# A change to a kernel

A Trainium2 kernel in raw Bass. Each change is traced through the code before it is run; then its result is given, and at the end why.

## The inputs

From the reference program:

~~~python
kernel_name = 'mk_macaron_d2_jaxref_r8_5182d2'
~~~

The reference program's inputs, by name, type and shape:

~~~text
L0_attn_hidden_states: float32 [2, 1024, 256]
L0_attn_Wq: float32 [256, 256]
L0_attn_Wk: float32 [256, 256]
L0_attn_Wv: float32 [256, 256]
L0_attn_Wo: float32 [256, 256]
L0_ffn_proj1: float32 [1024, 256]
L0_ffn_proj1_bias: float32 [1024]
L0_ffn_proj2: float32 [256, 1024]
L0_ffn_proj2_bias: float32 [256]
L0_ffn_gate_w: float32 [256, 8]
L1_attn_Wq: float32 [2048, 256]
L1_attn_Wk: float32 [512, 256]
L1_attn_Wv: float32 [512, 256]
L1_attn_Wo: float32 [256, 2048]
L1_attn_bo: float32 [256]
L1_ffn_W1: float32 [6, 1024, 256]
L1_ffn_B1: float32 [6, 1024]
L1_ffn_W2: float32 [6, 256, 1024]
L1_ffn_B2: float32 [6, 256]
L1_ffn_LN_G: float32 [5, 256]
L1_ffn_LN_B: float32 [5, 256]
~~~

## The kernel

This version passes the check below. Parts that the changes do not touch are left out, as marked.

~~~python
from contextlib import ExitStack
import concourse.bass as bass
import numpy as np
from concourse import mybir
from concourse.alu_op_type import AluOpType as ALU
PART = 128
BATCH, SEQ, DIM = 2, 1024, 256
TOKENS = BATCH * SEQ
HIDDEN = 1024
BLOCKS = 6
CHUNK = 512
CHUNKS = TOKENS // CHUNK
TILES = TOKENS // PART
TPC = CHUNK // PART
KD = DIM // PART
HT = HIDDEN // PART
EPS = 1e-5
HEADS = 16
HD0 = DIM // HEADS
HD1 = 128
KV1 = 4
GROUP = 4
GROUPS = BATCH * HEADS // GROUP
QT = SEQ // PART
# ... lines 25 to 35 left out
HROW = PART // 2
VW = HD0 + 1
V_W = 4 * KD * DIM
P_STEPS = 3
# ... lines 40 to 46 stand in the diff
PRE = (0, 1, 3)
def build(nc, a):
    f32, f32r, i32, bf16 = mybir.dt.float32, mybir.dt.float32r, mybir.dt.int32, mybir.dt.bfloat16
    ACT = mybir.ActivationFunctionType
    AX = mybir.AxisListType
    ctx = ExitStack()
    with ctx:
        def sb(name, shape, dt=f32, stack=ctx):
            return stack.enter_context(nc.sbuf_tensor(name, shape, dt))
        def sem(name):
            return ctx.enter_context(nc.semaphore(name))
        x = sb("x", [PART, TILES, DIM])
        xT = sb("xT", [PART, 2, KD, TOKENS], f32r)
# ... lines 60 to 63 left out
        rows = sb("rows", [PART, 1 + 2 * BLOCKS, DIM])
# ... lines 65 to 87 left out
        att = ExitStack()
# ... lines 89 to 92 left out
        v_sb = sb("v_sb", [PART, 2, QT, HD1], f32r, att)
        w_o1 = sb("w_o1", [PART, 2, GROUP * DIM], f32r, att)
        p_lo = sb("p_lo", [PART, P_AT(4)], f32, att)
        p_hi = sb("p_hi", [PART, P_AT(8) - P_AT(4)], f32, att)
        pT = sb("pT", [PART, 2, PT_SLOTS, CHUNK], f32r, att)
# ... lines 98 to 127 stand in the diff
        y_ps = ps[:, YPS:YPS + 2, :].rearrange("p b (t e) -> p (b t) e", e=DIM)
        in_loaded = sem("in_loaded")
        lnb_loaded = sem("lnb_loaded")
        tab_ready = sem("tab_ready")
# ... lines 132 to 139 left out
        mm2_done = sem("mm2_done")
# ... lines 141 to 146 left out
        aff_done = sem("aff_done")
        xTh_done = sem("xTh_done")
        xT_ready = sem("xT_ready")
# ... lines 150 to 154 left out
        att_tab = sem("att_tab")
        ident_ready = sem("ident_ready")
        a_loaded = sem("a_loaded")
        a_high = sem("a_high")
        a_low = sem("a_low")
        proj_ready = sem("proj_ready")
        rope_term = sem("rope_term")
        rope_taken = sem("rope_taken")
        rope_sum = sem("rope_sum")
        rope_high = sem("rope_high")
        rope_low = sem("rope_low")
        v_ready = sem("v_ready")
        v_taken = sem("v_taken")
        v_ones = sem("v_ones")
        k_ones = sem("k_ones")
# ... lines 170 to 194 left out
        rope_stored = [sem(f"rope_stored_{s}") for s in range(2)]
# ... lines 196 to 200 left out
        def phase(k):
            p = Phase()
            p.k, p.blocks, p.l1 = k, FFN_BLOCKS[k], FFN_BLOCKS[k] > 1
            p.g0, p.n0 = CHUNKS * sum(FFN_BLOCKS[:k]), sum(FFN_BLOCKS[:k])
            p.pre = k in PRE
            p.s0 = p.g0 + CHUNKS * sum(j in PRE for j in range(k + 1))
            p.entries = sum(j in PRE for j in range(k + 1))
            p.norms0 = p.s0 - (CHUNKS - 1) * p.entries
            if k == 3:
                p.s0, p.norms0 = p.s0 - EARLY, p.norms0 + 1
            p.tab = 1 if p.l1 else 0
            p.xb0 = CHUNKS * BLOCKS if k == 3 else 0
            p.last = "final" if k == 3 else "last"
            return p
# ... lines 215 to 237 left out
        def tail(p):
            return (p.g0 + CHUNKS * p.blocks - 1, p.s0 + CHUNKS * p.blocks - 1, CHUNKS - 1,
                    p.blocks - 1, (p.n0 + p.blocks - 1) % 2, p.last)
        def positive(v):
            return not isinstance(v, int) or v > 0
        def wait(e, semaphore, v):
            if positive(v):
                e.wait_ge(semaphore, v)
# ... lines 246 to 252 left out
        def pe_transpose_chunk(pe, s):
            pe.wait_ge(xn_ready, s + 1)
            wait(pe, aff_done, s)
            for k in range(KD):
                for t in range(TPC):
                    last = nc.tensor.transpose(ps[:, TPS + k, t * PART:(t + 1) * PART],
                                               xn[:, t, k * PART:(k + 1) * PART], ident[:])
            last.then_inc(tr_ready, 1)
        def pe_step(pe, p, at, prev):
# ... lines 262 to 268 left out
            def mm1(j):
                wait(pe, gelu_done, HT * g + j + 1 - 4)
                first = True
                for wp, xp in PARTS:
                    for k in range(KD):
# ... lines 274 to 278 left out
                        first = False
# ... lines 280 to 294 left out
        def pe_second(pe, at, j):
            g, s, c, blk, par, kind = at
            pe.wait_ge(low_done, HT * g + j + 1)
            for t in range(TPC):
                if j == 0 and t % 2 == 0:
                    wait(pe, y_free, 2 * g - 1 + t // 2)
                for n, (hp, wp) in enumerate(PARTS):
                    last = nc.tensor.matmul(
                        y_ps[:, t, :], hid[:, hp, j % 4, t * PART:(t + 1) * PART],
                        w[par][:, wp, 1, j * DIM:(j + 1) * DIM],
                        start=j == 0 and n == 0 and t % 2 == 0, stop=j == HT - 1 and n == 2,
                        skip_group_check=True)
                if j == HT - 1 and t == 1:
# ... lines 308 to 314 stand in the diff
            if p.last != "final":
                pe_transpose_chunk(pe, tail(p)[1])
        def act_affine(act, s, c, row):
            wait_apart(act, (tr_ready, s + 1),
                       (xT_ready, s))
            for k in range(KD):
                last = nc.scalar.activation(xTf[:, k, :], ps[:, TPS + k, :], ACT.Identity,
                                            bias=bT[:, bass.ds(row * KD + k, 1)],
                                            scale=gT[:, bass.ds(row * KD + k, 1)])
            last.then_inc(aff_done, 1)
            wait_apart(act, (aff_done, s + 1))
            nc.scalar.activation(xT[:, 0, :, bass.ds(c * CHUNK, CHUNK)], xTf[:], ACT.Copy)\
                .then_inc(xTh_done, 1)
        def act_step(act, p, at, prev):
            g, s, c, blk, par, kind = at
            def gelu(j):
                wait_apart(act, (hid_ready, HT * g + j + 1),
                           (low_done, HT * g + j + 1 - 4))
                nc.scalar.activation(gel[:, j % 4, :], ps[:, HPS + j % 4, :], ACT.Gelu,
                                     bias=b1[:, bass.ds((p.tab + blk) * HT + j, 1)]).then_inc(gelu_done, 1)
            def high(j):
                act.wait_ge(gelu_done, HT * g + j + 1)
                wait(act, mm2_done, HT * g + j + 1 - 4)
                nc.scalar.activation(hid[:, 0, j % 4, :], gel[:, j % 4, :], ACT.Copy).then_inc(round_done, 1)
            for j in range(HT + 1):
                if j < HT:
                    gelu(j)
                if j >= 1:
# ... lines 343 to 348 stand in the diff
                    act_affine(act, prev[1], prev[2], prev[3] + 1 if prev[5] == "inner" else 0)
        NORM_LINKS = 14
        def dve_take(dve, p, at):
            g, s, c, blk, par, kind = at
            tiles = bass.ds(c * TPC, TPC)
            if p.l1:
                dve.wait_ge(xb_ready, p.xb0 + CHUNKS * blk + c + 1)
            for bank in range(2):
                two = slice(2 * bank, 2 * bank + 2)
                if p.l1:
                    add = xb[:, bass.ds(c * TPC + 2 * bank, 2), :]
                else:
                    add = rows[:, B2_0:B2_0 + 1, :].broadcast_to([PART, 2, DIM])
                if bank == 0:
                    dve.wait_ge(y_half, g + 1)
                else:
                    dve.wait_ge(mm2_done, HT * g + HT)
                nc.vector.tensor_tensor(rb[:, two, :], y_ps[:, two, :], add, ALU.add).then_inc(y_free, 1)
            dve.wait_ge(y_free, 2 * g + 2)
            if kind != "inner":
                nc.vector.scalar_tensor_tensor(x[:, tiles, :], rb[:], 0.5, x[:, tiles, :], ALU.mult, ALU.add)\
                    .then_inc(x_updated, 1)
                wait_apart(dve, (x_updated, CHUNKS * p.k + c + 1))
        def dve_norm(dve, s, c, inner, xb_made, before, chunks=1, early=False):
# ... lines 373 to 381 left out
            tiles = TPC * chunks
# ... lines 383 to 417 left out
        def dve_low_input(dve, s, c):
            dve.wait_ge(xTh_done, s + 1)
            chunk = bass.ds(c * CHUNK, CHUNK)
            nc.vector.tensor_tensor(xT[:, 1, :, chunk], xTf[:], xT[:, 0, :, chunk].bitcast(f32),
                                    ALU.subtract).then_inc(xT_ready, 1)
        def dve_step(dve, p, at, prev):
            g, s, c, blk, par, kind = at
            def low(j):
                dve.wait_ge(round_done, HT * g + j + 1)
                nc.vector.tensor_tensor(hid[:, 1, j % 4, :], gel[:, j % 4, :],
                                        hid[:, 0, j % 4, :].bitcast(f32), ALU.subtract).then_inc(low_done, 1)
# ... lines 429 to 433 left out
            if prev is not None and prev[5] != "final":
                parts = dve_norm(dve, prev[1], prev[2], prev[5] == "inner", xb_before(p, prev),
                                 prev[1] - p.s0 + p.norms0)
            for j in range(HT):
                low(j)
                if late and (c == 0 or j == 0):
# ... lines 440 to 445 stand in the diff
                    dve_take(dve, p, prev)
                if 2 <= j < 6:
                    for part in parts[:2 if j >= 4 else 1]:
                        part()
# ... lines 450 to 460 left out
        def dve_entry(dve, p):
# ... lines 462 to 465 left out
            for part in parts[:-CHUNKS]:
                part()
            for c in range(CHUNKS + 1):
                if c < CHUNKS:
                    parts[c - CHUNKS]()
                if c > 0:
# ... lines 472 to 485 stand in the diff
        def pool_residual(pool, c):
            nc.gpsimd.tensor_tensor(xb[:, bass.ds(c * TPC, TPC), :], xn[:], rows[:, B2_1:B2_1 + 1, :]
                                    .broadcast_to([PART, TPC, DIM]), ALU.add).then_inc(xb_ready, 1)
        def pool_xb(pool, s, c, blk, scaled):
            wait_apart(pool, (xn_ready, s + 1))
            tiles = bass.ds(c * TPC, TPC)
            def row(r):
# ... lines 493 to 563 left out
        def in_order(engine, heads, first=0, last=GROUP, closing=None):
# ... lines 565 to 655 left out
        def a1_piece(part, which, h=0, k=0):
# ... lines 657 to 781 left out
        def dve_att(dve, i1):
# ... lines 783 to 791 left out
            def low(h, m):
                q0 = key_tile(m)[2]
# ... lines 794 to 813 left out
            def add_head(h, r):
# ... lines 815 to 818 left out
                for t in range(2):
                    dst = x[:, bass.ds(b * QT + 2 * r + t, 1), :].rearrange("p o e -> p (o e)")
# ... lines 821 to 824 left out
            def early(h, n):
# ... lines 826 to 828 left out
                nc.vector.tensor_tensor(xT[:, 1, k, cols], ps[:, MISC_PS, :], xT[:, 0, k, cols].bitcast(f32),
                                        ALU.subtract).then_inc(misc_free, 1)
# ... lines 831 to 837 left out
        def pool_split_a1(pool, i, first, pieces=range(10)):
            wait_apart(pool, (w1_loaded, 16 * (i + 1)))
            for piece in pieces:
                tile, at = (w_kvq, piece) if piece < 6 else (w_o1, piece - 6)
                cols = slice(at * DIM, (at + 1) * DIM)
                if not first:
                    wait_apart(pool, (misc_ready, A1_MISC * (i - 1) + last_use(piece)))
                nc.gpsimd.tensor_copy(tile[:, 0, cols], a1_raw[:, piece, :]).then_inc(w1_high, 1)
# ... lines 846 to 946 stand in the diff
                    sp.wait_ge(t_ready, T_GROUP * (g - 2))
                b, first = g // GROUP, g % GROUP * GROUP
                for a in range(2):
# ... lines 950 to 956 stand in the diff
                sp.wait_ge(ring_free, RING.index(("N", g)) + 1)
# ... lines 958 to 982 stand in the diff
                load_maxima(g)
                if 1 <= g < GROUPS - 2:
                    load_heads(g + 2)
        TILE_STEPS = [(qc, kt) for qc in range(2) for kt in range(4 * qc + 4)]
        ROW_STEPS = [(3, 0), (2, 0), (1, 0), (0, 0), (7, 1), (6, 1), (5, 1), (4, 1), (4, 0), (5, 0), (6, 0), (7, 0)]
        T_GROUP = 2 * len(TILE_STEPS)
        AHEAD, AV_LAG = 8, 1
        RING_PS = (4, 5, 7)
        AV0_PS = 6
        def plan_a0():
            todo, last_t = [], T_GROUP * GROUPS
            def rows_of(j):
                g, (u, p) = j // T_GROUP, divmod(j % T_GROUP, 2)
                todo.append(("U", g, u, p))
                if j % T_GROUP == T_GROUP - 1:
# ... lines 998 to 1004 stand in the diff
                j = T_GROUP + AHEAD + 2 * i + half
                if j < last_t:
                    rows_of(j)
                elif j == last_t + 1:
                    todo.append(("N", GROUPS - 1))
            for i in range(steps + AV_LAG):
# ... lines 1011 to 1013 left out
                if i >= AV_LAG:
                    g, s = divmod(i - AV_LAG, len(TILE_STEPS))
                    todo.append(("A", g, s))
                    qc, kt = TILE_STEPS[s]
# ... lines 1018 to 1034 left out
        def run_a0(todo):
            for word in PLAN:
                if word[0] in todo:
                    todo[word[0]](*word[1:])
        def tile_step(s):
            qc, kt = TILE_STEPS[s]
            q0 = max(0, kt - 4 * qc) * PART
            return qc, kt, q0, CHUNK - q0, kt >= 4 * qc
        def row_step(u):
            qt, kc = ROW_STEPS[u]
# ... lines 1045 to 1048 left out
        def pe_attend_a0(pe):
            def ring(item):
                n, bank = ring_bank(item)
                wait(pe, ring_free, n - 2)
                return bank
            def causal(a, dst, turned, part):
                rows64 = slice(a * HROW, (a + 1) * HROW)
# ... lines 1056 to 1071 stand in the diff
                        last[a] = causal(a, dst[a][:, width - PART:width], 0, part)
                for a in range(2):
                    last[a].then_inc(ring_ready, 1)
# ... lines 1075 to 1088 stand in the diff
                        last = causal(a, dst[a], 1, part)
                last.then_inc(t_ready, 1)
            def weighted(g, s):
# ... lines 1092 to 1097 stand in the diff
                    mine = slice(32 * h, 32 * h + 32)
# ... lines 1099 to 1105 stand in the diff
                dst = ring(("N", g))
                pe.wait_ge(max_joined, g + 1)
                nc.tensor.transpose(dst[:, 0:PART], nmx[:, g % 2, :], ident[:]).then_inc(ring_ready, 1)
            def turn_context(g, qc):
                dst = ring(("C", g, qc))
# ... lines 1111 to 1115 left out
            def turn_back(b, k, half):
                dst = ring(("E", b, k, half))
                pe.wait_ge(ring_free, RING.index(("C", GROUP * b + GROUP - 1, 1)) + 1)
# ... lines 1119 to 1122 left out
            def output(b, r):
                dst = ring(("O", b, r))
                pe.wait_ge(ring_free, RING.index(("E", b, 1, 1)) + 1)
                pe.wait_ge(a_low, 4)
                first = True
                for t in range(2):
                    tok = slice((2 * r + t) * PART, (2 * r + t + 1) * PART)
                    for cp, wp in PARTS:
                        for k in range(KD):
                            last = nc.tensor.matmul(dst[:, t * DIM:(t + 1) * DIM], ctxT0[:, cp, k, tok],
                                                    w_o[:, wp, k * DIM:(k + 1) * DIM], start=first,
# ... lines 1134 to 1147 stand in the diff
                if g:
                    act.wait_ge(ring_ready, RING.index(("C", g - 1, qc)) + 1)
                nc.scalar.activation(ctx_raw[:, qc, :], ps[:, AV0_PS, :], ACT.Copy).then_inc(ctx_taken, 1)
            def high_maxima(g):
# ... lines 1152 to 1155 left out
                nc.scalar.activation(nmT[:, g % 2, 0, :], src[0:GROUP * QT, 0:PART], ACT.Copy).then_inc(ring_high, 1)
            def high_context(b, k, half):
                n, src = ring_bank(("E", b, k, half))
                act.wait_ge(ring_ready, n + 1)
                if b:
# ... lines 1161 to 1170 stand in the diff
                    dve.wait_ge(ring_ready, n + 1)
                    nc.vector.tensor_reduce(nmx[:, g % 2, at:at + 1], src[:, 0:width], AX.X, ALU.max, negate=True)\
                        .then_inc(ring_free, 1)
            def join_maxima(g):
                dve.wait_ge(ring_free, RING.index(("U", g, len(ROW_STEPS) - 1, 1, 1)) + 1)
# ... lines 1176 to 1178 left out
            def low_maxima(g):
                _, src = ring_bank(("N", g))
                dve.wait_ge(ring_high, BY_BOTH.index(("N", g)) + 1)
                nc.vector.tensor_tensor(nmT[:, g % 2, 1, :], src[0:GROUP * QT, 0:PART],
                                        nmT[:, g % 2, 0, :].bitcast(f32), ALU.subtract).then_inc(ring_free, 1)
            def normalise(g, qc):
# ... lines 1185 to 1187 left out
                if (g, qc) != (0, 0):
                    dve.wait_ge(ring_free, RING.index(("C", g - 1 + qc, 1 - qc)) + 1)
# ... lines 1190 to 1198 left out
            def low_context(b, k, half):
                _, src = ring_bank(("E", b, k, half))
                cols = slice(half * CHUNK, (half + 1) * CHUNK)
                dve.wait_ge(ring_high, BY_BOTH.index(("E", b, k, half)) + 1)
                nc.vector.tensor_tensor(ctxT0[:, 1, k, cols], src, ctxT0[:, 0, k, cols].bitcast(f32), ALU.subtract)\
                    .then_inc(ring_free, 1)
            def output(b, r):
                n, src = ring_bank(("O", b, r))
                dst = x[:, b * QT + 2 * r:b * QT + 2 * r + 2, :]
# ... lines 1208 to 1215 stand in the diff
        ATT_BEFORE = {1: 0, 3: 1}
        def x_ready(e, k):
            if k == 0:
                e.wait_ge(in_loaded, 16 * N_IN)
# ... lines 1220 to 1232 left out
        def _(sp):
            for t in range(CHUNKS):
                tiles = slice(t * TPC, (t + 1) * TPC)
                sp.dma_start(x[:, tiles, :], a["x"].rearrange("(t p) e -> p t e", p=PART)[:, tiles, :])\
                    .then_inc(in_loaded, 16)
            sp.dma_start(ident[:], a["ident"]).then_inc(in_loaded, 16)
            sp.dma_start(b1[:], a["b1"]).then_inc(in_loaded, 16)
            sp.dma_start(gT[:, KD:], a["gT"]).then_inc(in_loaded, 16)
            sp.dma_start(bT[:, KD:], a["bT"]).then_inc(in_loaded, 16)
            sp.dma_start(rows[:], a["rows"].partition_broadcast(PART)).then_inc(in_loaded, 16)
            sp.dma_start(lnb[:], a["lnb"].partition_broadcast(PART)).then_inc(lnb_loaded, 16)
# ... lines 1244 to 1250 left out
            for k in range(PHASES):
# ... lines 1252 to 1267 left out
                if k == 3:
                    sp.wait_ge(w1_split, 10 * GROUPS)
# ... lines 1270 to 1275 left out
            for c in range(CHUNKS):
                sp.wait_ge(x_updated, CHUNKS * (PHASES - 1) + c + 1)
                sp.dma_start(a["out"].rearrange("(t p) e -> p t e", p=PART)[:, c * TPC:(c + 1) * TPC, :],
                             x[:, c * TPC:(c + 1) * TPC, :]).then_inc(out_stored, 16)
            sp.wait_ge(out_stored, 16 * CHUNKS)
        @block.gpsimd
        def _(pool):
# ... lines 1283 to 1288 left out
            nc.gpsimd.tensor_copy(steps_b[:], steps_raw).then_inc(ident_ready, 1)
            nc.gpsimd.tensor_tensor(rows[:, B2_1 + 1:B2_1 + BLOCKS, :], rows[:, B2_1 + 1:B2_1 + BLOCKS, :],
                                    lnb[:], ALU.add).then_inc(rows_ready, 1)
            pool.wait_ge(rows_ready, 1)
# ... lines 1293 to 1299 stand in the diff
                    pool.wait_ge(mm2_done, HT * p.g0)
                    pool_split_a1(pool, 0, True, range(6, 10))
                    for c in range(CHUNKS):
                        pool.wait_ge(xn_ready, S_ATT[1] - CHUNKS + 1 + c)
                        tiles = slice(c * TPC, (c + 1) * TPC)
                        nc.gpsimd.tensor_tensor(x[:, tiles, :], x[:, tiles, :], rows[:, BO:BO + 1, :]
                                                .broadcast_to([PART, TPC, DIM]), ALU.add).then_inc(bo_added, 1)
# ... lines 1307 to 1320 left out
        @block.scalar
        def _(act):
            act.wait_ge(in_loaded, 16 * N_IN)
            act.wait_ge(tab_ready, 1)
# ... lines 1325 to 1331 stand in the diff
                    act.wait_ge(av_done, 12 * GROUP * GROUPS)
                    entry_high(act, p, (2, 3))
                if p.pre and k != 3:
                    x_ready(act, k)
# ... lines 1336 to 1344 stand in the diff
            dve.wait_ge(ident_ready, 3)
# ... lines 1346 to 1352 stand in the diff
                if p.pre:
                    x_ready(dve, k)
                dve_entry(dve, p)
                walk(p, dve, lambda at, prev: dve_step(dve, p, at, prev))
                dve_tail(dve, p)
        @block.tensor
        def _(pe):
            pe.wait_ge(in_loaded, 16 * N_IN)
            for k in range(PHASES):
# ... lines 1362 to 1368 stand in the diff
                pre_posts(pe, k, lambda p, s, c: pe_transpose_chunk(pe, s))
                walk(p, pe, lambda at, prev: pe_step(pe, p, at, prev))
                pe_tail(pe, p)
def rotation():
# ... lines 1373 to 1379 left out
def layout(d):
# ... lines 1381 to 1387 left out
    def heads(w, swap=False):
# ... lines 1389 to 1393 left out
    row, col, half = np.arange(PART)[:, None] % HROW, np.arange(PART)[None], PART // 2
# ... lines 1395 to 1400 left out
    for n in range(KV1):
        rows = slice(n * HD1, (n + 1) * HD1)
# ... lines 1403 to 1429 left out
~~~

## The check

Each version is built for the chip and then run in the instruction-level simulator with its race detector on. The run must end, and the outputs must be finite and agree with the reference within bounds. A version can fail by a data race, a semaphore race, a deadlock, NaN or inf, wrong values, a read of memory that it has not written, or a refusal by the build. The simulator fills memory that was never written with NaN and refuses most reads of bytes that still belong to an earlier tile.

## Change 1, to the kernel above

~~~diff
--- before.py
+++ after.py
@@ -40,7 +40,6 @@
 STACK = 3 * HD0
 LAG = 3
 V_ROWS = TILES * (HEADS * VW + HD0) + 6 * PART + TPC * GROUP
-SECOND_ROT = 6 * KD * HIDDEN - (V_ROWS + QT * DIM + 2 * CHUNK)
 def P_AT(qt):
     return PART * qt * (qt + 1) // 2
 PARTS = ((1, 0), (0, 1), (0, 0))
@@ -98,30 +97,34 @@
         ctxT = sb("ctxT", [PART, 2, SEQ], f32r, att)
         att.close()
         att = ExitStack()
-        qk_own = sb("qk_own", [PART, 2, 2, SEQ], f32r, att)
+        rot_in = ExitStack()
+        rot = sb("rot", [PART, 4, SEQ], f32, rot_in)
+        rot_in.close()
+        pT0_last = sb("pT0_last", [PART, GROUP, CHUNK], f32, att)
+        ctx_n = sb("ctx_n", [PART, QT, DIM], f32, att)
         v_f = sb("v_f", [PART, TILES, HEADS * VW + HD0], f32, att)
         nmx = sb("nmx", [PART, 2, PART], f32, att)
         nmT = sb("nmT", [GROUP * QT, 2, 2, PART], f32r, att)
         rec = sb("rec", [PART, TPC, GROUP], f32, att)
+        sb("to_second_w", [PART, 4 * KD * HIDDEN - V_ROWS], f32, att)
         w_in = ExitStack()
         w_qkv = sb("w_qkv", [PART, 2, V_W + KD * DIM], f32r, w_in)
-        w_o = sb("w_o", [PART, 2, KD * DIM], f32r, w_in)
         w_in.close()
-        ctx_n = sb("ctx_n", [PART, QT, DIM], f32, att)
+        ctxT0 = sb("ctxT0", [PART, 2, KD, SEQ], f32r, att)
         ctx_raw = sb("ctx_raw", [PART, 2, CHUNK], f32, att)
-        sb("past_w_o", [PART, SECOND_ROT], f32, att)
-        rot_in = ExitStack()
-        rot = sb("rot", [PART, 4, SEQ], f32, rot_in)
-        rot_in.close()
-        ctxT0 = sb("ctxT0", [PART, 2, KD, SEQ], f32r, att)
+        w_o = sb("w_o", [PART, 2, KD * DIM], f32r, att)
+        q_own = sb("q_own", [PART, 2, SEQ], f32r, att)
         turn = ExitStack()
         rope = sb("rope", [PART, 3, 2, CHUNK], f32, turn)
         rope_hl = sb("rope_hl", [PART, 2, 2, CHUNK], f32r, turn)
         turn.close()
-        pT0 = sb("pT0", [PART, P_STEPS, GROUP, CHUNK], f32, att)
+        pT0_first = sb("pT0_first", [PART, P_STEPS - 1, GROUP, CHUNK], f32, att)
+        sb("past_rope", [PART, 2, CHUNK], f32, att)
+        k_own = sb("k_own", [PART, 2, SEQ], f32r, att)
         att.close()
-        QK = [qk_own[:, :, :, :]] \
-            + [xT[:, part, :, :].rearrange("p k (c n) -> p k c n", c=2) for part in range(2)]
+        PT0 = [pT0_first[:, n, :, :] for n in range(P_STEPS - 1)] + [pT0_last[:, :, :]]
+        QK = [(q_own[:, :, :], k_own[:, :, :])] \
+            + [tuple(xT[:, part, :, b * SEQ:(b + 1) * SEQ] for part in range(2)) for b in range(BATCH)]
         qk_dram = nc.dram_tensor("qk_dram", (2, DIM, 2, TOKENS), f32, kind="Internal").ap()
         ps = ctx.enter_context(nc.psum_tensor("ps", [PART, 8, CHUNK], f32))
         HPS, YPS, TPS = 0, 4, 6
@@ -308,7 +311,7 @@
                     last.then_inc(y_half, 1)
             last.then_inc(mm2_done, 1)
         def pe_tail(pe, p):
-            if p.k == 2:
+            if p.k in (0, 2):
                 return
             for j in range(HT - LAG, HT):
                 pe_second(pe, tail(p), j)
@@ -343,6 +346,8 @@
                     high(j - 1)
                 if j == 3 and splits_next(p, kind):
                     act_split(act, p, at)
+                if p.k == 0 and prev is None and 4 <= j < 8:
+                    act_split_a0(act, j - 4)
                 if first_block(p, at) and (c, j) in ((0, HT), (1, 5)):
                     act_affine(act, p.s0 - EARLY + c, EARLY + c, 0)
                 if j == HT and prev is not None and prev[5] != "final":
@@ -440,6 +445,10 @@
                     late.pop(0)()
                 if opening and (c, j) == (1, 5):
                     dve_low_input(dve, p.s0 - 1, EARLY + 1)
+                if p.k == 0 and prev is None and 5 <= j < 8:
+                    dve_split_a0(dve, j - 5)
+                    if j == 7:
+                        dve_split_a0(dve, 3)
                 if j == 4 and splits_next(p, kind):
                     dve_split(dve, p, at)
                 if j == 1 and prev is not None:
@@ -472,14 +481,12 @@
                     dve_low_input(dve, s + c - 1, c - 1)
         def dve_tail(dve, p):
             g, s, c, blk, par, kind = tail(p)
-            if p.k == 2:
+            if p.k in (0, 2):
                 return
             dve_take(dve, p, tail(p))
             if p.last != "final":
                 for part in dve_norm(dve, s, c, False, xb_before(p, tail(p)), s - p.s0 + p.norms0):
                     part()
-                if p.k == 0:
-                    dve_split_a0(dve)
                 dve_low_input(dve, s, c)
         xb_flat = xb[:, :, :].rearrange("p t e -> p (t e)")
         xb_raw = xb_flat.rearrange("p (h n) -> p h n", h=2)
@@ -846,101 +853,60 @@
                 pool.wait_ge(w1_high, 10 * i + piece + 1)
                 nc.gpsimd.tensor_tensor(tile[:, 1, cols], a1_raw[:, piece, :], tile[:, 0, cols].bitcast(f32),
                                         ALU.subtract).then_inc(w1_split, 1)
-        PIECES = [(qk, half) for qk in range(2) for half in range(KD)]
-        N_PIECES = BATCH * CHUNKS // 2 * len(PIECES)
+        PIECES = [(chunk, qk, half) for chunks, halves in (((0, 1), (0,)), ((0, 1), (1,)), ((2, 3), (0, 1)))
+                  for chunk in chunks for half in halves for qk in range(2)]
+        N_PIECES = len(PIECES)
+        V_FROM, U_FROM, U_EACH = 4, 6, 3
         def a0_split(piece):
             if piece == 3:
                 return w_o, slice(0, KD * DIM), slice(V_W + KD * DIM, A0_W)
             cols = (slice(V_W, V_W + KD * DIM), slice(0, 2 * KD * DIM), slice(2 * KD * DIM, V_W))[piece]
             return w_qkv, cols, cols
-        def rope_pieces(e, body):
+        def rope_piece(n):
+            chunk, qk, half = PIECES[n]
+            return chunk * CHUNK, chunk * CHUNK % SEQ, qk, half, n % 2
+        def value_tiles(n):
+            return [t for t in (2 * (n - V_FROM), 2 * (n - V_FROM) + 1) if 0 <= t < TILES]
+        def value_half(t):
+            return ps[:, AV0_PS, t % 2 * DIM:(t % 2 + 1) * DIM]
+        def act_split_a0(act, piece):
+            act.wait_ge(a_loaded, 16)
+            tile, to, of = a0_split(piece)
+            nc.scalar.activation(tile[:, 0, to], xb_flat[:, of], ACT.Copy).then_inc(a_high, 1)
+        def dve_split_a0(dve, piece):
+            tile, to, of = a0_split(piece)
+            dve.wait_ge(a_high, piece + 1)
+            nc.vector.tensor_tensor(tile[:, 1, to], xb_flat[:, of], tile[:, 0, to].bitcast(f32), ALU.subtract)\
+                .then_inc(a_low, 1)
+        def pool_rope_a0(pool):
+            def low_part(n):
+                pool.wait_ge(rope_high, n + 1)
+                nc.gpsimd.tensor_tensor(rope_hl[:, 1, n % 2, :], rope[:, 2, n % 2, :],
+                                        rope_hl[:, 0, n % 2, :].bitcast(f32), ALU.subtract).then_inc(rope_low, 1)
+            def ones(buffer):
+                nc.gpsimd.memset(buffer[1].bitcast(f32), 1.0).then_inc(k_ones, 1)
+            pool.wait_ge(mm2_done, HT * CHUNKS)
             for n in range(N_PIECES):
-                chunk, (qk, half) = n // len(PIECES), PIECES[n % len(PIECES)]
-                body(n, chunk * CHUNK, chunk * CHUNK % SEQ, qk, half, n % 2)
-        def pe_project_a0(pe):
-            pe.wait_ge(xT_ready, S_ATT[0])
-            def piece(n, token, seq, qk, half, slot):
+                pool.wait_ge(rope_taken, n + 1)
                 if n >= 2:
-                    pe.wait_ge(rope_taken, n - 1)
-                for swap in range(2):
-                    pe.wait_ge(a_low, qk + 2)
-                    first = True
-                    for wp, xp in PARTS:
-                        for k in range(KD):
-                            at = ((2 * qk + swap) * KD + k) * DIM + half * PART
-                            last = nc.tensor.matmul(ps[:, 2 * slot + swap, :], w_qkv[:, wp, at:at + PART],
-                                                    xT[:, xp, k, bass.ds(token, CHUNK)], start=first,
-                                                    stop=(wp, xp) == (0, 0) and k == KD - 1)
-                            first = False
-                last.then_inc(proj_ready, 1)
-                values(n)
-            def values(t):
-                wait(pe, v_taken, t - 3)
-                first = True
-                for wp, xp in PARTS:
-                    for k in range(KD):
-                        last = nc.tensor.matmul(ps[:, 4 + t % 4, 0:DIM],
-                                                xT[:, xp, k, t * PART:(t + 1) * PART],
-                                                w_qkv[:, wp, V_W + k * DIM:V_W + (k + 1) * DIM], start=first,
-                                                stop=(wp, xp) == (0, 0) and k == KD - 1)
-                        first = False
-                last.then_inc(v_ready, 1)
-            rope_pieces(pe, piece)
-            pe.wait_ge(v_taken, TILES)
-            pe.wait_ge(rope_taken, N_PIECES)
-        def act_split_a0(act):
-            act.wait_ge(a_loaded, 16)
-            act.wait_ge(mm2_done, HT * CHUNKS)
-            for piece in range(4):
-                tile, to, of = a0_split(piece)
-                nc.scalar.activation(tile[:, 0, to], xb_flat[:, of], ACT.Copy).then_inc(a_high, 1)
-        def dve_split_a0(dve):
-            for piece in range(4):
-                tile, to, of = a0_split(piece)
-                dve.wait_ge(a_high, piece + 1)
-                nc.vector.tensor_tensor(tile[:, 1, to], xb_flat[:, of], tile[:, 0, to].bitcast(f32), ALU.subtract)\
-                    .then_inc(a_low, 1)
-        def act_project_a0(act):
-            def piece(n, token, seq, qk, half, slot):
-                act.wait_ge(v_ready, n + 1)
-                nc.scalar.activation(v_f[:, n, 0:HEADS * VW].rearrange("p (h d) -> p h d", h=HEADS)[:, :, 0:HD0],
-                                     ps[:, 4 + n % 4, 0:DIM].rearrange("p (h d) -> p h d", h=HEADS),
-                                     ACT.Copy).then_inc(v_taken, 1)
-                act.wait_ge(rope_sum, n + 1)
-                if n >= 2:
-                    act.wait_ge(rope_stored[slot], 16 * (n // 2))
-                nc.scalar.activation(rope_hl[:, 0, slot, :], rope[:, 2, slot, :], ACT.Copy)\
-                    .then_inc(rope_high, 1)
-            act.wait_ge(v_ones, 1)
-            rope_pieces(act, piece)
-        def dve_project_a0(dve):
-            def low_part(n):
-                dve.wait_ge(rope_high, n + 1)
-                nc.vector.tensor_tensor(rope_hl[:, 1, n % 2, :], rope[:, 2, n % 2, :],
-                                        rope_hl[:, 0, n % 2, :].bitcast(f32), ALU.subtract).then_inc(rope_low, 1)
-            def piece(n, token, seq, qk, half, slot):
-                dve.wait_ge(proj_ready, n + 1)
-                for term in range(2):
-                    nc.vector.tensor_tensor(rope[:, term, slot, :], ps[:, 2 * slot + term, :],
-                                            rot[:, 2 * qk + term, seq:seq + CHUNK], ALU.mult)\
-                        .then_inc(rope_taken if term else rope_term, 1)
+                    pool.wait_ge(rope_low, n - 1)
+                nc.gpsimd.tensor_tensor(rope[:, 2, n % 2, :], rope[:, 0, n % 2, :], rope[:, 1, n % 2, :],
+                                        ALU.add).then_inc(rope_sum, 1)
                 if n:
                     low_part(n - 1)
-                dve.wait_ge(rope_taken, n + 1)
-                nc.vector.tensor_tensor(rope[:, 2, slot, :], rope[:, 0, slot, :], rope[:, 1, slot, :],
-                                        ALU.add).then_inc(rope_sum, 1)
-            dve.wait_ge(att_tab, 16)
-            rope_pieces(dve, piece)
+                if n == 1:
+                    ones(QK[0])
+                    nc.gpsimd.memset(v_f[:], 1.0).then_inc(v_ones, 1)
+                if n == 2:
+                    nc.gpsimd.memset(nmx[:], 0.0).then_inc(v_ones, 1)
+                if n == 9:
+                    pool.wait_ge(proj_ready, 8)
+                    pool.wait_ge(v_ready, QT)
+                    ones(QK[1])
             low_part(N_PIECES - 1)
-        def pool_ones_a0(pool):
-            pool.wait_ge(mm2_done, HT * CHUNKS)
-            nc.gpsimd.memset(v_f[:], 1.0).then_inc(v_ones, 1)
-            nc.gpsimd.memset(nmx[:], 0.0).then_inc(v_ones, 1)
-            for n, buffer in enumerate(QK):
-                if n == 1:
-                    pool.wait_ge(proj_ready, N_PIECES)
-                    pool.wait_ge(v_ready, TILES)
-                nc.gpsimd.memset(buffer[:, 1, :, :].bitcast(f32), 1.0).then_inc(k_ones, 1)
+            pool.wait_ge(proj_ready, N_PIECES)
+            pool.wait_ge(v_ready, TILES)
+            ones(QK[2])
         def sp_project_a0(sp, load):
             def load_heads(g):
                 if g >= 3:
@@ -950,7 +916,7 @@
                     for qk, parts in enumerate(((0, 0, 1), (0, 1, 0))):
                         for r, part in enumerate(parts):
                             row = a * HROW + r * HD0
-                            sp.dma_start(QK[g % 3][row:row + HD0, qk, :, :].bitcast(f32),
+                            sp.dma_start(QK[g % 3][qk][row:row + HD0, :, :].bitcast(f32),
                                          qk_dram[qk, first * HD0:(first + GROUP) * HD0, part, b * SEQ:(b + 1) * SEQ]
                                          .rearrange("(p a d) n -> a d p n", p=2, a=2)[a]).then_inc(qk_loaded[g % 3], 16)
             def load_maxima(g):
@@ -958,25 +924,27 @@
                 for h in range(GROUP):
                     for part in range(2):
                         row = h % 2 * HROW + STACK + part
-                        sp.dma_start(QK[g % 3][row:row + 1, 0, h // 2, :].rearrange("o (t n) -> o t n", n=PART)
+                        sp.dma_start(QK[g % 3][0][row:row + 1, h // 2, :].rearrange("o (t n) -> o t n", n=PART)
                                      .bitcast(f32),
                                      nmT[h * QT:(h + 1) * QT, g % 2, part, :].bitcast(f32))\
                             .then_inc(mx_loaded[g % 3], 16)
-            def piece(n, token, seq, qk, half, slot):
+            for n in range(N_PIECES):
+                token, seq, qk, half, slot = rope_piece(n)
                 sp.wait_ge(rope_low, n + 1)
                 sp.dma_start(qk_dram[qk, half * PART:(half + 1) * PART, :, bass.ds(token, CHUNK)],
                              rope_hl[:, :, slot, :].bitcast(f32)).then_inc(rope_stored[slot], 16)
-                if n == N_PIECES // 2:
+                if n == 4:
                     for stored in rope_stored:
-                        sp.wait_ge(stored, 16 * N_PIECES // 4)
+                        sp.wait_ge(stored, 32)
                     sp.wait_ge(k_ones, 1)
                     load_heads(0)
-            rope_pieces(sp, piece)
+                if n == 9:
+                    sp.wait_ge(k_ones, 2)
+                    load_heads(1)
             sp.wait_ge(a_low, 4)
             load(1, 0, xb_raw)
             sp.wait_ge(k_ones, 3)
-            for g in (1, 2):
-                load_heads(g)
+            load_heads(2)
             for stored in rope_stored:
                 sp.wait_ge(stored, 16 * N_PIECES // 2)
             for g in range(GROUPS):
@@ -998,7 +966,17 @@
                     todo.append(("J", g))
                 if g and j % T_GROUP == 1:
                     todo.append(("N", g - 1))
-            for j in range(T_GROUP + AHEAD):
+            todo.append(("S",))
+            norm = {0: (0,), 1: (1,), 2: (2, 3), 3: (4, 5)}
+            for n in range(N_PIECES):
+                todo.append(("P", n))
+                todo += [("L", k) for k in norm.get(n, ())]
+                if n == V_FROM - 1:
+                    todo.append(("G",))
+                if n >= U_FROM:
+                    for j in range((n - U_FROM) * U_EACH, min((n - U_FROM + 1) * U_EACH, T_GROUP + AHEAD)):
+                        rows_of(j)
+            for j in range((N_PIECES - U_FROM) * U_EACH, T_GROUP + AHEAD):
                 rows_of(j)
             late, steps = {}, last_t // 2
             def rows_beside(i, half):
@@ -1056,16 +1034,52 @@
                 at = (2 * turned + part) * PART
                 return nc.tensor.matmul(dst[:, part * HROW:(part + 1) * HROW], steps_b[rows64, at:at + PART],
                                         steps_b[rows64, 4 * PART:4 * PART + HROW], start=False, stop=part == 1)
+            def second_tail():
+                for j in range(HT - 3, HT):
+                    pe_second(pe, tail(phase(0)), j)
+            def piece(n):
+                token, seq, qk, half, slot = rope_piece(n)
+                pe.wait_ge(a_low, qk + 2)
+                pe.wait_ge(xT_ready, S_ATT[0] - (2 if n < 8 else 0))
+                if n >= 2:
+                    pe.wait_ge(rope_taken, n - 1)
+                for swap in range(2):
+                    first = True
+                    for wp, xp in PARTS:
+                        for k in range(KD):
+                            at = ((2 * qk + swap) * KD + k) * DIM + half * PART
+                            last = nc.tensor.matmul(ps[:, 2 * slot + swap, :], w_qkv[:, wp, at:at + PART],
+                                                    xT[:, xp, k, bass.ds(token, CHUNK)], start=first,
+                                                    stop=(wp, xp) == (0, 0) and k == KD - 1)
+                            first = False
+                last.then_inc(proj_ready, 1)
+                for t in value_tiles(n):
+                    values(t)
+            def values(t):
+                if t == 0:
+                    pe.wait_ge(aff_done, S_ATT[0])
+                wait(pe, v_taken, t - 1)
+                first = True
+                for wp, xp in PARTS:
+                    for k in range(KD):
+                        last = nc.tensor.matmul(value_half(t), xT[:, xp, k, t * PART:(t + 1) * PART],
+                                                w_qkv[:, wp, V_W + k * DIM:V_W + (k + 1) * DIM],
+                                                start=first and t % 2 == 0,
+                                                stop=(wp, xp) == (0, 0) and k == KD - 1, skip_group_check=True)
+                        first = False
+                last.then_inc(v_ready, 1)
             def rows(g, u, p):
                 qt, kc, width, diagonal = row_step(u)
+                if (g, u, p) == (0, 0, 0):
+                    pe.wait_ge(aff_done, S_ATT[0])
                 if (u, p) == (0, 0):
                     pe.wait_ge(qk_loaded[g % 3], 192 * (g // 3 + 1))
                 dst = [ring(("U", g, u, p, a)) for a in range(2)]
                 last = [None, None]
                 for a in range(2):
                     stack = slice(a * HROW, a * HROW + STACK)
-                    last[a] = nc.tensor.matmul(dst[a][:, 0:width], QK[g % 3][stack, 0, p, qt * PART:(qt + 1) * PART],
-                                               QK[g % 3][stack, 1, p, kc * CHUNK:kc * CHUNK + width],
+                    last[a] = nc.tensor.matmul(dst[a][:, 0:width], QK[g % 3][0][stack, p, qt * PART:(qt + 1) * PART],
+                                               QK[g % 3][1][stack, p, kc * CHUNK:kc * CHUNK + width],
                                                start=True, stop=not diagonal)
                 for part in range(2 if diagonal else 0):
                     for a in range(2):
@@ -1075,14 +1089,16 @@
             def tiles(g, s, p):
                 qc, kt, q0, width, diagonal = tile_step(s)
                 i = T_GROUP * g + 2 * s + p
+                if (g, s, p) == (0, 0, 0):
+                    pe.wait_ge(rope_taken, N_PIECES)
                 if (s, p) == (0, 0):
                     pe.wait_ge(mx_loaded[g % 3], 128 * (g // 3 + 1))
                 wait(pe, t_exp, i - 1)
                 dst = [ps[:, 2 * p + a, 0:width] for a in range(2)]
                 for a in range(2):
                     stack = slice(a * HROW, a * HROW + STACK + 2)
-                    last = nc.tensor.matmul(dst[a], QK[g % 3][stack, 1, p, kt * PART:(kt + 1) * PART],
-                                            QK[g % 3][stack, 0, p, qc * CHUNK + q0:(qc + 1) * CHUNK],
+                    last = nc.tensor.matmul(dst[a], QK[g % 3][1][stack, p, kt * PART:(kt + 1) * PART],
+                                            QK[g % 3][0][stack, p, qc * CHUNK + q0:(qc + 1) * CHUNK],
                                             start=True, stop=not diagonal)
                 for part in range(2 if diagonal else 0):
                     for a in range(2):
@@ -1092,6 +1108,8 @@
                 qc, kt, q0, width, _ = tile_step(s)
                 step = len(TILE_STEPS) * g + s
                 pe.wait_ge(t_exp, 2 * step + 2)
+                if (g, s) == (0, 0):
+                    pe.wait_ge(v_taken, TILES)
                 if kt == 0:
                     wait(pe, ctx_taken, 2 * g + qc)
                 for h in range(GROUP):
@@ -1099,7 +1117,7 @@
                     at = (g % GROUP * GROUP + h) * VW
                     last = nc.tensor.matmul(ps[mine, AV0_PS, q0:q0 + width],
                                             v_f[:, g // GROUP * QT + kt, at:at + 32],
-                                            pT0[:, step % P_STEPS, h, 0:width], start=kt == 0,
+                                            PT0[step % P_STEPS][:, h, 0:width], start=kt == 0,
                                             stop=kt == 4 * qc + 3, skip_group_check=True)
                 last.then_inc(av0_done, 1)
             def turn_maxima(g):
@@ -1134,14 +1152,15 @@
                                                     stop=(cp, wp) == (0, 0) and k == KD - 1, skip_group_check=True)
                             first = False
                 last.then_inc(ring_ready, 1)
-            run_a0(dict(U=rows, T=tiles, A=weighted, N=turn_maxima, C=turn_context, E=turn_back, O=output))
+            run_a0(dict(S=second_tail, P=piece, G=lambda: pe_transpose_chunk(pe, tail(phase(0))[1]),
+                        U=rows, T=tiles, A=weighted, N=turn_maxima, C=turn_context, E=turn_back, O=output))
         def act_attend_a0(act):
             def tiles(g, s, p):
                 width = tile_step(s)[3]
                 step = len(TILE_STEPS) * g + s
                 act.wait_ge(t_ready, 2 * step + p + 1)
                 wait(act, av0_done, step - P_STEPS + 1)
-                nc.scalar.activation(pT0[:, step % P_STEPS, 2 * p:2 * p + 2, 0:width],
+                nc.scalar.activation(PT0[step % P_STEPS][:, 2 * p:2 * p + 2, 0:width],
                                      ps[:, 2 * p:2 * p + 2, 0:width], ACT.Exp).then_inc(t_exp, 1)
             def take_context(g, qc):
                 act.wait_ge(av0_done, len(TILE_STEPS) * g + 8 * qc + 4)
@@ -1161,10 +1180,27 @@
                     act.wait_ge(ring_ready, RING.index(("O", b - 1, 3)) + 1)
                 nc.scalar.activation(ctxT0[:, 0, k, half * CHUNK:(half + 1) * CHUNK], src, ACT.Copy)\
                     .then_inc(ring_high, 1)
-            run_a0(dict(T=tiles, X=take_context, N=high_maxima, E=high_context))
+            def piece(n):
+                slot = n % 2
+                for t in value_tiles(n):
+                    if t == 0:
+                        act.wait_ge(v_ones, 1)
+                    act.wait_ge(v_ready, t + 1)
+                    nc.scalar.activation(
+                        v_f[:, t, 0:HEADS * VW].rearrange("p (h d) -> p h d", h=HEADS)[:, :, 0:HD0],
+                        value_half(t).rearrange("p (h d) -> p h d", h=HEADS), ACT.Copy).then_inc(v_taken, 1)
+                act.wait_ge(rope_sum, n + 1)
+                if n >= 2:
+                    act.wait_ge(rope_stored[slot], 16 * (n // 2))
+                nc.scalar.activation(rope_hl[:, 0, slot, :], rope[:, 2, slot, :], ACT.Copy)\
+                    .then_inc(rope_high, 1)
+            run_a0(dict(P=piece, G=lambda: act_affine(act, tail(phase(0))[1], CHUNKS - 1, 0),
+                        T=tiles, X=take_context, N=high_maxima, E=high_context))
         def dve_attend_a0(dve):
             def rows(g, u, p):
                 qt, kc, width, _ = row_step(u)
+                if (g, u, p) == (0, 0, 0):
+                    dve.wait_ge(v_ones, 2)
                 for a in range(2):
                     n, src = ring_bank(("U", g, u, p, a))
                     at = (GROUP * kc + 2 * p + a) * QT + qt
@@ -1208,8 +1244,20 @@
                 dve.wait_ge(ring_ready, n + 1)
                 nc.vector.tensor_tensor(dst, src.rearrange("p (t e) -> p t e", t=2), dst, ALU.add)\
                     .then_inc(ring_free, 1)
-            dve.wait_ge(v_ones, 2)
-            run_a0(dict(U=rows, J=join_maxima, N=low_maxima, C=normalise, E=low_context, O=output))
+            p, at = phase(0), tail(phase(0))
+            norm = dve_norm(dve, at[1], at[2], False, 0, at[1] - p.s0 + p.norms0)
+            def piece(n):
+                token, seq, qk, half, slot = rope_piece(n)
+                dve.wait_ge(proj_ready, n + 1)
+                if n >= 2:
+                    dve.wait_ge(rope_sum, n - 1)
+                for term in range(2):
+                    nc.vector.tensor_tensor(rope[:, term, slot, :], ps[:, 2 * slot + term, :],
+                                            rot[:, 2 * qk + term, seq:seq + CHUNK], ALU.mult)\
+                        .then_inc(rope_taken if term else rope_term, 1)
+            dve.wait_ge(att_tab, 16)
+            run_a0(dict(S=lambda: dve_take(dve, p, at), P=piece, L=lambda k: norm[k](),
+                        G=lambda: dve_low_input(dve, at[1], at[2]), U=rows, J=join_maxima, N=low_maxima, C=normalise, E=low_context, O=output))
         steps_raw = rb[:, 1:TPC, :].rearrange("p t e -> p (t e)")[:, 0:STEPS]
         ATT_END = {0: (ring_free, len(RING)), 1: (misc_free, A1_MISC * GROUPS + 2 * EARLY)}
         S_ATT = {0: CHUNKS * 2, 1: CHUNKS * (2 + 1 + 1 + BLOCKS)}
@@ -1293,7 +1341,7 @@
             for k in range(PHASES):
                 p = phase(k)
                 if k == 1:
-                    pool_ones_a0(pool)
+                    pool_rope_a0(pool)
                 if k == 3:
                     pool.wait_ge(mm2_done, HT * (p.g0 - CHUNKS))
                     pool_split_a1(pool, 0, True, range(6))
@@ -1325,7 +1373,6 @@
             for k in range(PHASES):
                 p = phase(k)
                 if k == 1:
-                    act_project_a0(act)
                     act_attend_a0(act)
                 if k == 3:
                     attention(act, "act", act_att)
@@ -1336,9 +1383,7 @@
                     entry_high(act, p)
                 pre_posts(act, k, lambda p, s, c: act_affine(act, s, c, 0))
                 walk(p, act, lambda at, prev: act_step(act, p, at, prev))
-                if k == 0:
-                    act_split_a0(act)
-                if p.last != "final" and k != 2:
+                if k == 1:
                     act_affine(act, tail(p)[1], CHUNKS - 1, 0)
         @block.vector
         def _(dve):
@@ -1346,7 +1391,6 @@
             for k in range(PHASES):
                 p = phase(k)
                 if k == 1:
-                    dve_project_a0(dve)
                     dve_attend_a0(dve)
                 if k == 3:
                     attention(dve, "dve", dve_att)
@@ -1362,7 +1406,6 @@
                 p = phase(k)
                 if k == 1:
                     pe.wait_ge(ident_ready, 3)
-                    pe_project_a0(pe)
                     pe_attend_a0(pe)
                 if k == 3:
                     attention(pe, "pe", pe_att)
~~~

### Trace

1. Hunks in order.
- Line 40: `SECOND_ROT` removed.
- Line 98: att SBUF re-laid. `rot` comes first, aliased by `pT0_last` and `ctx_n`. `w_qkv` is aliased by `ctxT0` and `ctx_raw`, `rope`/`rope_hl` by `pT0_first` and `past_rope`. New are `q_own`, `k_own`, `PT0` and tuple `QK`.
- `pe_tail`, `dve_tail`: phase 0 returns early.
- `act_step`, `dve_step`: weight split moved into step g=0 (`a_high`, `a_low`).
- Line 846: new `PIECES` order; `value_half` in bank 6; `pool_rope_a0` (`rope_sum`, `rope_low`, `k_ones`, `v_ones`).
- `sp_project_a0`: `load_heads(0)` at n=4, `load_heads(1)` at n=9.
- `plan_a0`: new words S, P, L, G; U rows from n=6.
- Attend functions: pieces, values, tail work, new waits.
- Main bodies: project calls removed; ScalarE tail affine only at k==1.

2. Layout, fp32 words per partition. `KD*HIDDEN` is 2048, apparently one weight slab, so one `w[par]` holds 8192 words; the `w` allocation is left out. `pT0_last`+`ctx_n` = 4096 = `rot`. `V_ROWS` = 4608+768+16 = 5392 matches `v_f`, `nmx`, `nmT`, `rec`, and the pad brings these to 8192. `w_qkv` starts at 12288 and covers 5120, and `w_o` follows at 12288+4096+1024 = 17408, just past it. `q_own` runs 18432 to 20480, `rope` to 23552, `rope_hl` to 25600, and `k_own` 25600 to 27648. The old end was 4096+12288+4096+6144 = 26624, so growth is 4 KiB, and the SBUF total cannot be formed.

3. Early split. Does `act_split_a0` overwrite live FFN weights, now that `act.wait_ge(mm2_done, HT * CHUNKS)` is gone? The old `rot`, loaded early by DMA, sat at 4096+6*2048 = 16384, and the old weights at 9488 needed the wait. The pad name puts the second `w` at 12288, running to 20480. The split writes 12288 to 18432, inside that slab, and phase 0 uses `par` = 0 only. The `a_loaded` and `att_tab` loads are left out. The VectorE part waits `a_high >= piece + 1`, with pieces at j=5,6,7,7 against ScalarE j=4..7, so no cycle forms. `load(1, 0, xb_raw)` still follows `a_low >= 4`.

4. GpSimd and the phase-0 buffers. `pool.wait_ge(mm2_done, HT * CHUNKS)` = 32 is reached by `second_tail` (j=5,6,7; `HT - 3` equals `HT - LAG`). All memsets follow it. VectorE's `rope` writes follow `dve_take`, which waits `mm2_done >= 8*3+8` = 32. The load into `q_own` waits `k_ones >= 1`, which is also after it.

5. Banks 0 to 3 for pieces. P0 follows `pe_second(j=7)`, which waits `low_done >= 32`, downstream of the last `gelu` read. Piece n≥2 waits `rope_taken >= n - 1`, so VectorE has left that slot's banks. First T waits `rope_taken >= 16`, which covers all four banks.

6. `xT_ready`. `S_ATT[0]` = 8 and tail s = 4+3 = 7, so chunk c raises it to 5+c. Pieces 0 to 7 use chunks 0 and 1 and wait for 6. Pieces 8 onward wait for 8, given by G. Values t=0..7 (n=4..7) read tokens 0 to 1023, and t=8..15 come at n=8..11. Each read has its chunk.

7. G after P3. TensorE waits `xn_ready >= 8`, from norm parts 0 to 5 (four parts before the change at j=2..5 give 1+1+2+2 = 6 calls; the body of `dve_norm` is left out). It writes banks 6 and 7. `values(0)` and the first U row wait `aff_done >= 8`. Ring banks 4 and 5 were `y_ps`, read in S, which precedes the norm and so `aff_done` 8.

8. Rope chain. VectorE piece n waits `rope_sum >= n - 1` before rewriting its slot. GpSimd waits `rope_taken >= n + 1` and `rope_low >= n - 1`, and `rope_low` n-2 implies `rope_high` n-2. `low_part(n)` waits `rope_high`, whose ScalarE op waited `rope_stored[slot] >= 16 * (n // 2)`. The add also reads term 0, signalled only on `rope_term`; it relies on term 1 finishing later in VectorE's queue, which the Trainium skill (PSUM — Partial Sum Buffer) calls strict FIFO. This edge is possible trouble only.

9. `load_heads`. At n=4, both `rope_stored` at 32 mean pieces 0 to 3 (half 0, chunks 0 and 1), which are rows 0 to 63 for group 0. Piece 4 increments slot 0 too: can it help reach 32? ScalarE piece 4 waited `rope_stored[0] >= 32` beforehand, so no. At n=9, group 1 needs pieces 1 and 3. At n=4, SP's wait on `rope_stored[1] >= 32` covered them. `QK[1]` is now `xT[:, part, :, 0:1024]`, whose memset waits `proj_ready >= 8` and `v_ready >= 8`, its last readers. Group 2 needs half 1, pieces 4 to 7, ordered through `rope_low` 16.

10. `value_half`. t=0 writes `ps[:, 6, 0:256]`, t=1 writes `ps[:, 6, 256:512]`, on all 128 partitions. The flags hold: `start` is set on even t only, and the odd group finds its bits clear and overwrites.

11. Who touches bank 6 at the same time? The only guard is `wait(pe, v_taken, t - 1)`. At t=0, the value -1 is skipped; six matmuls run and the last raises `v_ready` to 1. At t=1 the value is 0, `positive` is false, and no wait is emitted, so TensorE starts six matmuls into columns 256 to 511 at once. ScalarE's `act.wait_ge(v_ready, 1)` passes at that same moment and its Copy reads columns 0 to 255 of bank 6. Nothing places that Copy after t=1's matmuls: `v_ones >= 1` came at GpSimd's n=1.

12. Later trips. t=2 waits `v_taken >= 1` and writes half 0 while ScalarE may still be reading t=1 from half 1. t=15 waits `v_taken >= 14` (tile 13) while tile 14 is read. Every trip has a TensorE write and a ScalarE read unordered in one bank. The old code used `ps[:, 4 + t % 4, 0:DIM]`, a separate bank per tile in flight. The Trainium skill (PSUM — Partial Sum Buffer) states that two engines in one bank and quadrant collide even on disjoint columns, and that guards must go by bank. `skip_group_check=True` adds no ordering. This suspicion ends in a PSUM bank conflict.

13. Remaining aliases. `weighted` (0,0) waits `v_taken >= 16` before reusing bank 6. Exp into `PT0` waits `t_ready`, behind `rope_taken >= 16`, which frees `rot`. `pT0_first` (4096 words) also covers `rope[:, 2]` and `rope_hl[:, 0]`. ScalarE's piece 15 precedes the first Exp, but GpSimd's `low_part(15)` reads them later. `mx_loaded` orders that: `load_maxima` follows SP's wait for all stores. GpSimd operands are all in SBUF.

14. Weighing. No deadlock appears in the printed waits, and the 4 KiB growth cannot be tested against the limit. The bank 6 overlap is unordered on every schedule and is met at t=0/1 in piece 4. The term-0 edge of step 8 ranks below it. The version should fail by a data race, a PSUM bank conflict between `values(t)` and ScalarE's copy of the other half.

Verdict before the run: it fails with a data race (chance of passing: 20 in 100).

### Result

The version failed with a data race.

~~~text
PsumBankConflict: PSUM bank conflict (core 0): Activation READ(ps) and the earlier PE WRITE(ps) both use PSUM bank 6, partitions 0-31, and nothing orders them: the earlier instruction is PE instruction #712 and engine Activation is only synchronized with PE instructions through #706.
Prior Instruction I-11699 :  PE Matmult out=[dt.float32@ps_set+3328:[[4096, 128], [1, 256]]] in=[dt.float32r@w_qkv_set+2304:[[5120, 128], [1, 256]], dt.float32r@xT_set+2176:[[8192, 128], [1, 128]]] start_tensor_calc=False stop_tensor_calc=True tile_size=(128, 128) tile_position=(0, 0)  update:S[v_ready]++1
Current Instruction I-1316 : ACT Activation wait:S[v_ready]>=1 out=[dt.float32@v_f_set:[[4608, 128], [17, 16], [1, 16]]] in=[dt.float32@ps_set+3072:[[4096, 128], [1, 256]], 0, 1, 0] func=ActivationFunctionType.Copy  update:S[v_taken]++1
~~~

## Trying a fix

Steps 11 and 12 found this. PE #712 is the last matmul of the odd half (column offset 256 of bank 6), while Activation, released by `v_ready` at 1, reads the other half. Each `values(t)` must wait for every earlier copy; one wait serves both parities.

~~~diff
--- before.py
+++ after.py
@@ -1059,5 +1059,5 @@
                 if t == 0:
                     pe.wait_ge(aff_done, S_ATT[0])
-                wait(pe, v_taken, t - 1)
+                wait(pe, v_taken, t)
                 first = True
                 for wp, xp in PARTS:
~~~

Tile t now starts after t copies, and copy t waits for `v_ready` at t + 1, so TensorE and ScalarE alternate in bank 6. The copies need only `v_ones`, raised at GpSimd's n=1, and `v_ready`, so no cycle should form. Bank flags and space stay as they were. The remaining risk is a second fault later in the run, in the new aliases or in the left-out ring and norm lines, which this early stop hid. Chance of passing: 77 in 100.

The patched version passed the check.

The run confirms that the conflict in bank 6 is gone and that no second fault stops the check; the patched version was not run on a chip. `wait(pe, v_taken, t)` cures it and gives up computing one tile while another is copied. "must wait for every earlier copy" is too strong: one `v_ready` increment and one Copy per pair, with the next pair's first matmul waiting for that Copy, would also do. "need only" is false: ScalarE's queue also holds earlier `rope_sum` and `rope_stored` waits.

## Why change 1 failed

The rule comes from the Trainium skill (PSUM — Partial Sum Buffer): two engines may not use one bank and quadrant at once, even on disjoint columns. It reports a collision error and wrong reads on trn2, so a chip would be harmed whenever the accesses overlap (not run). Before the change each tile in flight had its own bank, `ps[:, 4 + t % 4, 0:DIM]`.

The trace in hindsight. Step 11 decided it and named the pair that the message reports.

Step 9 is false in "group 1 needs pieces 1 and 3": group 1 loads rows 64 to 127 of both `qk` values, so it needs pieces 0 to 3, which the two waits `sp.wait_ge(stored, 32)` cover. Step 12's "Every trip" overstates: the writes of t=0 meet no Copy, so it holds for t=1 to 15.

Steps 2 and 3 guessed the place of `w` from left-out lines; step 7 rested on the unprinted `dve_norm`, and its "four parts" is a slip: j=2..5 are four trips, which make six calls. The build accepted the layout. The patched version leaves the term-0 edge of step 8 as it was and passed the check with it.

To carry over. When a change packs two matmul outputs into halves of one PSUM bank, check that the waits keep TensorE's writes apart from any ScalarE or VectorE access, read or write, to that bank and quadrant, not merely to the same columns. Evaluate the wait value on the first trips, where it may be zero and be dropped.
